# A change to a kernel

A Trainium2 kernel in Tile for eight cores. Each change is traced through the code before it is run; then its result is given, and at the end why.

## The inputs

From the reference program:

~~~python
kernel_name = 'mk_xattn_ffn_d1_seqx_r4_f2c84f'
~~~

The reference program's inputs, by name, type and shape, before any split over the cores:

~~~text
x: bfloat16 [1, 2048, 256]
ctx_768: bfloat16 [1, 1601, 192]
L0_xattn_Wq: bfloat16 [256, 1024]
L0_xattn_Wk: bfloat16 [192, 1024]
L0_xattn_Wv: bfloat16 [192, 1024]
L0_xattn_Wo: bfloat16 [1024, 256]
L0_xattn_bo: bfloat16 [256]
L0_ffn_router_w: bfloat16 [8, 256]
L0_ffn_w1: bfloat16 [8, 256, 1024]
L0_ffn_b1: bfloat16 [8, 1024]
L0_ffn_w2: bfloat16 [8, 1024, 256]
L0_ffn_b2: bfloat16 [8, 256]
~~~

## The kernel

This version passes the check below.

~~~python
from concourse import mybir
import concourse.bass as bass
from concourse.masks import make_identity
F32 = mybir.dt.float32
BF = mybir.dt.bfloat16
I32 = mybir.dt.int32
AF = mybir.ActivationFunctionType
ALU = mybir.AluOpType
AX = mybir.AxisListType
SEQ, D, NK, DC = 2048, 256, 1601, 192
NE, HID = 8, 1024
CAP = 513
NKT = 13
GROUPS = [list(range(8))]
W8 = ("core_a", "core_b", "hbm")
def input_shard_spec():
    return {
        "L0_xattn_Wq": (None, W8),
        "L0_xattn_Wk": (None, W8),
        "L0_xattn_Wv": (None, W8),
    }
def kernel(tc, ins, outs):
    nc = tc.nc
    x = ins["x"].rearrange("b s d -> (b s) d")
    ctx = ins["ctx_768"].rearrange("b s d -> (b s) d")
    out = outs[0].rearrange("b s d -> (b s) d")
    with tc.sbuf_pool(name="const", bufs=1) as cp, \
            tc.sbuf_pool(name="work", bufs=2) as wp, \
            tc.sbuf_pool(name="pp", bufs=10) as ppool, \
            tc.psum_pool(name="ps_s", bufs=2) as ps_s, \
            tc.psum_pool(name="ps_o", bufs=1) as ps_o, \
            tc.psum_pool(name="ps_m", bufs=2) as ps_m:
        xin = cp.tile([128, 4, D], BF, name="xin")
        cin = cp.tile([128, NKT, DC], BF, name="cin")
        cv = ctx[0:1536, :].rearrange("(p n) d -> p n d", n=12)
        wq = cp.tile([128, 2, 128], BF, name="wq")
        wk = cp.tile([96, 2, 128], BF, name="wk")
        wv = cp.tile([96, 2, 128], BF, name="wv")
        for g in range(2):
            nc.sync.dma_start(out=xin[:, 2 * g:2 * g + 2, :], in_=x[256 * g:256 * g + 256, :].rearrange("(n p) d -> p n d", p=128))
        nc.scalar.dma_start(out=cin[:, 0:4, :], in_=cv[:, 0:4, :])
        nc.scalar.dma_start(out=wk[:], in_=ins["L0_xattn_Wk"].rearrange("(k p) m -> p k m", p=96))
        nc.sync.dma_start(out=wq[:], in_=ins["L0_xattn_Wq"].rearrange("(k p) m -> p k m", p=128))
        nc.scalar.dma_start(out=wv[:], in_=ins["L0_xattn_Wv"].rearrange("(k p) m -> p k m", p=96))
        pid_sp = nc.sync.partition_id()
        xo = cp.tile([128, 2, D], BF, name="xo")
        nc.sync.dma_start(out=cin[:, 4:12, :], in_=cv[:, 4:12, :])
        nc.sync.dma_start(out=xo[:], in_=x.rearrange("(h t) d -> t h d", h=2)[bass.ds(pid_sp * 128, 128), :, :])
        nc.sync.dma_start(out=cin[0:65, 12, :], in_=ctx[1536:1601, :])
        bo = cp.tile([128, D], BF, name="bo")
        nc.sync.dma_start(out=bo[:], in_=ins["L0_xattn_bo"][:].partition_broadcast(128))
        rw = cp.tile([8, D], BF, name="rw")
        nc.sync.dma_start(out=rw[:], in_=ins["L0_ffn_router_w"][:, :])
        b1r = cp.tile([64, 128], BF, name="b1r")
        nc.sync.dma_start(out=b1r[:], in_=ins["L0_ffn_b1"].rearrange("e (j p) -> (e j) p", p=128))
        b2 = cp.tile([8, D], BF, name="b2")
        nc.sync.dma_start(out=b2[:], in_=ins["L0_ffn_b2"][:, :])
        wo = cp.tile([128, 8, D], BF, name="wo")
        nc.sync.dma_start(out=wo[:], in_=ins["L0_xattn_Wo"].rearrange("(r p) d -> p r d", p=128))
        w1 = cp.tile([128, NE, 2, HID], BF, name="w1")
        w2 = cp.tile([128, NE, 8, D], BF, name="w2")
        wz = cp.tile([128, 512], BF, name="wz")
        nc.vector.memset(wz[:], 0.0)
        ident = cp.tile([128, 128], BF, name="ident")
        make_identity(nc, ident[:])
        ones = cp.tile([128, 128], BF, name="ones")
        nc.vector.memset(ones[:], 1.0)
        ebase = cp.tile([128, 1], F32, name="ebase")
        nc.vector.memset(ebase[:], 2.718281828459045)
        mhalf = cp.tile([128, 1], F32, name="mhalf")
        nc.vector.memset(mhalf[:], -0.5)
        hones = cp.tile([128, 2], BF, name="hones")
        nc.vector.memset(hones[:], 0.0)
        nc.vector.memset(hones[0:64, 0:1], 1.0)
        nc.vector.memset(hones[64:128, 1:2], 1.0)
        msk = cp.tile([128, 128], BF, name="msk")
        hsel = msk[:].rearrange("p (a b) -> p a b", a=2)[:, :, 0]
        kTt = cp.tile([128, 128], BF, name="kTt")
        kx = cp.tile([128, 32], BF, name="kx")
        gate = cp.tile([1, 2], BF, name="gate")
        def pool_consts():
            nc.gpsimd.memset(msk[:], 0.0)
            for hd in range(2):
                m3 = msk[:, hd * 64:hd * 64 + 64]
                for c in range(4):
                    nc.gpsimd.affine_select(out=m3, in_=m3, compare_op=ALU.not_equal, fill=1.0, base=-(32 * c + hd),
                                            pattern=[[0, 64]], channel_multiplier=1)
            nc.gpsimd.memset(kTt[:], 0.0)
            nc.gpsimd.memset(kx[:], 0.0)
            nc.gpsimd.iota(io[:], pattern=[[1, NT]], base=1, channel_multiplier=0)
        def load_weights():
            nc.sync.dma_start(out=gate[:, 0:1], in_=yall[1][0:1, 0, 0, 0:1])
            for e in range(NE):
                nc.sync.dma_start(out=w1[:, e], in_=ins["L0_ffn_w1"][e].rearrange("(k p) m -> p k m", p=128))
        def load_w2():
            nc.sync.dma_start(out=gate[:, 1:2], in_=oall[0][0:1, 0, 0:1])
            for e in range(NE):
                nc.sync.dma_start(out=w2[:, e], in_=ins["L0_ffn_w2"][e].rearrange("(k p) m -> p k m", p=128))
        def layernorm(tiles, outs_, tag):
            ln_apply(ln_stats(tiles, tag), tiles, outs_, tag)
        def ln_stats(tiles, tag):
            n = len(tiles)
            st = wp.tile([128, n, 6], F32, name=tag + "st")
            mv = wp.tile([128, n, 2], F32, name=tag + "mv")
            for i, t in enumerate(tiles):
                nc.vector.bn_stats(st[:, i, :], t)
            for i, t in enumerate(tiles):
                nc.vector.bn_aggr(mv[:, i, :], st[:, i, :])
            return mv
        def ln_rstd(mv, n, tag):
            ve = wp.tile([128, n], F32, name=tag + "ve")
            nc.vector.tensor_scalar(ve[:], mv[:, :, 1], 1e-5, None, op0=ALU.add)
            r = wp.tile([128, n], F32, name=tag + "r")
            nc.gpsimd.tensor_tensor(r[:], ve[:], mhalf[:].to_broadcast([128, n]), op=ALU.pow)
            return r
        def ln_apply(mv, tiles, outs_, tag, r=None):
            r = ln_rstd(mv, len(tiles), tag) if r is None else r
            for i, (t, o) in enumerate(zip(tiles, outs_)):
                nc.vector.tensor_scalar(o, t, mv[:, i, 0:1], r[:, i:i + 1], op0=ALU.subtract, op1=ALU.mult)
        cT = cp.tile([96, 2, NK], BF, name="cT")
        kT = cp.tile([128, 1536], BF, name="kT")
        v = cp.tile([128, 12, 128], BF, name="v")
        vt = cp.tile([128, 64], BF, name="vt")
        vx = cp.tile([128, 128], BF, name="vx")
        QT = cp.tile([128, SEQ], BF, name="QT")
        y1 = cp.tile([128, 4, D], BF, name="y1")
        yT = cp.tile([128, 2, 512], BF, name="yT")
        yo = cp.tile([128, 2, D], BF, name="yo")
        yoT = cp.tile([128, 2, 2, 128], BF, name="yoT")
        yall = [cp.tile([128, 8, 2, 128], BF, name=f"yall{h}") for h in range(2)]
        def ctx_ta(g):
            tiles = list(range(4 * g, min(4 * g + 4, NKT)))
            k0 = g * 512
            kn = min(512, NK - k0)
            pt = ps_m.tile([96, 2, 512], BF, name="m")
            for k in range(2):
                for i, t in enumerate(tiles):
                    n = min(128, NK - t * 128)
                    nc.tensor.transpose(pt[:, k, i * 128:i * 128 + n], cin[:n, t, k * 96:k * 96 + 96], ident[:n, :n])
            if g == 0:
                nc.scalar.copy(cT[:, :, 0:512], pt[:])
            else:
                nc.vector.tensor_copy(cT[:, :, k0:k0 + kn], pt[:, :, 0:kn])
        def ctx_kb(g):
            k0 = g * 512
            kn = min(512, NK - k0)
            pk = ps_m.tile([128, 512], F32, name="m")
            for k in range(2):
                nc.tensor.matmul(pk[:, 0:kn], lhsT=wk[:, k, :], rhs=cT[:, k, k0:k0 + kn], start=(k == 0), stop=(k == 1))
            if g == 0:
                nc.scalar.copy(kT[:, k0:k0 + kn], pk[:, 0:kn])
            elif g < 3:
                nc.vector.tensor_copy(kT[:, k0:k0 + kn], pk[:, 0:kn])
            else:
                for hd in range(2):
                    r = slice(hd * 64, hd * 64 + 64)
                    nc.vector.tensor_copy(kTt[r, r], pk[r, 0:64])
                    nc.vector.tensor_copy(kx[r, hd:hd + 1], pk[r, 64:65])
        def ctx_v(g):
            if g < 3:
                pv = ps_m.tile([128, 4, 128], F32, name="m")
                for i in range(4):
                    c0 = g * 512 + i * 128
                    for k in range(2):
                        nc.tensor.matmul(pv[:, i, :], lhsT=cT[:, k, c0:c0 + 128], rhs=wv[:, k, :], start=(k == 0), stop=(k == 1))
                nc.vector.tensor_copy(v[:, 4 * g:4 * g + 4, :], pv[:])
            else:
                pv = ps_m.tile([128, 64], F32, name="m")
                for hd in range(2):
                    for k in range(2):
                        nc.tensor.matmul(pv[hd * 64:hd * 64 + 64, :], lhsT=cT[:, k, 1536:1600],
                                         rhs=wv[:, k, hd * 64:hd * 64 + 64], start=(k == 0), stop=(k == 1))
                nc.vector.tensor_copy(vt[:], pv[:])
        def ctx_vx():
            px = ps_m.tile([128, 128], F32, name="m")
            for k in range(2):
                nc.tensor.matmul(px[:], lhsT=cT[:, k, 1600:1601].to_broadcast([96, 128]), rhs=wv[:, k, :], start=(k == 0), stop=(k == 1))
            nc.vector.tensor_tensor(vx[:], px[:], msk[:], op=ALU.mult)
        def q_first(warm):
            pt = ps_m.tile([128, 2, 512], BF, name="m")
            for i in range(4):
                for k in range(2):
                    nc.tensor.transpose(pt[:, k, i * 128:i * 128 + 128], y1[:, i, k * 128:k * 128 + 128], ident[:])
            nc.vector.tensor_copy(yT[:], pt[:])
            warm(2)
            pq = ps_m.tile([128, 512], F32, name="m")
            for k in range(2):
                nc.tensor.matmul(pq[:], lhsT=wq[:, k, :], rhs=yT[:, k, :], start=(k == 0), stop=(k == 1))
            nc.vector.tensor_copy(QT[:, 0:512], pq[:])
            warm(2)
        own = {}
        def own_ln():
            own["mv"] = ln_stats([xo[:, h, :] for h in range(2)], "ln1o")
            own["r"] = ln_rstd(own["mv"], 2, "ln1o")
        def own_ap():
            ln_apply(own["mv"], [xo[:, h, :] for h in range(2)], [yo[:, h, :] for h in range(2)], "ln1o", r=own["r"])
        def own_t():
            pt = ps_m.tile([128, 2, 2, 128], BF, name="m")
            for h in range(2):
                for k in range(2):
                    nc.tensor.transpose(pt[:, h, k, :], yo[:, h, k * 128:k * 128 + 128], ident[:])
            nc.vector.tensor_copy(yoT[:], pt[:])
            for h in range(2):
                with tc.collective(replica_groups=GROUPS, shared_outs=[yall[h][:]], sems=1) as cc:
                    (recv,) = cc.sems
                    inc = cc.remote_dma_broadcast_einops(yall[h][:].rearrange("p r k i -> p r (k i)"), yoT[:, h].rearrange("p k i -> p (k i)"),
                                                         remote_sem=recv, repeat="R p f -> S p R f")
                    cc.wait_inc(recv, inc, acquire=[yall[h][:]])
            load_weights()
        def q_rest(c):
            pq = ps_m.tile([128, 512], F32, name="m")
            r0 = 4 * (c % 2)
            for k in range(2):
                nc.tensor.matmul(pq[:], lhsT=wq[:, k, :], rhs=yall[c // 2][:, r0:r0 + 4, k, :], start=(k == 0), stop=(k == 1))
            nc.vector.tensor_copy(QT[:, c * 512:c * 512 + 512], pq[:])
        OT = cp.tile([128, SEQ], BF, name="OT")
        oall = [cp.tile([128, 8, 128], BF, name=f"oall{h}") for h in range(2)]
        px_ = cp.tile([128, 512], BF, name="px_")
        NS = 13
        p_t, p_all, od, acc_t = {}, {}, {}, {}
        POOL_T = {0: (2, 4, 7, 9), 1: (1, 3, 6, 8), 2: (1, 3, 6, 8), 3: (1, 3, 6, 8)}
        raw = set()
        def psum_add(c, t, p):
            a = acc_t.setdefault(c, [None, None])
            if t == 0:
                a[1] = p
                raw.add(id(p))
                return
            w = 1 if t in POOL_T[c] else 0
            eng = (nc.vector, nc.gpsimd)[w]
            if a[w] is None:
                a[w] = p
                raw.add(id(p))
                return
            if id(a[w]) in raw:
                raw.discard(id(a[w]))
                n = wp.tile([128, 2, 512], BF, name=f"acc{w}")
            else:
                n = a[w]
            eng.tensor_tensor(n[:], a[w][:], p[:], op=ALU.add)
            a[w] = n
            if t == 11 and c < 3:
                nc.vector.tensor_tensor(a[0][:], a[0][:], a[1][:], op=ALU.add)
                a.pop()
        def qk(i):
            c, t = divmod(i, NS)
            qs = slice(c * 512, c * 512 + 512)
            p = ppool.tile([128, 2, 512], BF, name="p")
            s = ps_s.tile([128, 2, 512], F32, name="s")
            if dummy.get(i):
                nc.tensor.matmul(s[:, 0, 0:dummy[i]], lhsT=wz[:, 0:128], rhs=wz[:, 0:dummy[i]], start=True, stop=True)
            if t < 12:
                for hd in range(2):
                    for kh in range(2):
                        k0 = t * 128 + kh * 64
                        nc.tensor.matmul(s[kh * 64:kh * 64 + 64, hd, :], lhsT=kT[hd * 64:hd * 64 + 64, k0:k0 + 64],
                                         rhs=QT[hd * 64:hd * 64 + 64, qs], start=True, stop=True)
                nc.scalar.activation(p[:], s[:], AF.Exp, scale=0.125)
            else:
                nc.tensor.matmul(s[:, 0, :], lhsT=kTt[:], rhs=QT[:, qs], start=True, stop=True)
                nc.scalar.activation(p[:, 0, :], s[:, 0, :], AF.Exp, scale=0.125)
            p_t[i] = p_all[i] = p
        dummy = {0: 512, 1: 512}
        def key_last():
            s = ps_s.tile([128, 512], F32, name="s")
            for c in range(4):
                nc.tensor.matmul(s[32 * c:32 * c + 32, :], lhsT=kx[:], rhs=QT[:, c * 512:c * 512 + 512], start=True, stop=True)
            nc.scalar.activation(px_[:], s[:], AF.Exp, scale=0.125)
        fin_at = {}
        def av(i, i_slot):
            c, t = divmod(i, NS)
            p = p_t.pop(i)
            if t == 0:
                od[c] = ps_o.tile([128, 2, 512], F32, name="o")
            o = od[c]
            if t < 12:
                for kh in range(2):
                    for hd in range(2):
                        r = slice(kh * 64, kh * 64 + 64)
                        nc.tensor.matmul(o[hd * 64:hd * 64 + 64, kh, :], lhsT=v[r, t, hd * 64:hd * 64 + 64], rhs=p[r, hd, :],
                                         start=(t == 0), stop=False, skip_group_check=True)
                return
            xr = slice(32 * c, 32 * c + 32)
            d = ps_m.tile([128, 4, 2], F32, name="m")
            qb = [slice(j * 128, j * 128 + 128) for j in range(4)]
            def den_acc(a):
                for j in range(4):
                    for hd in range(2):
                        nc.tensor.matmul(d[:, j, hd:hd + 1], lhsT=a[:, hd, qb[j]], rhs=ones[:, 0:1], start=False, stop=False,
                                         skip_group_check=True)
            for j in range(4):
                nc.tensor.matmul(d[:, j, :], lhsT=px_[xr, qb[j]], rhs=hsel[xr, :], start=True, stop=False, skip_group_check=True,
                                 tile_position=(32 * c, 0))
            if len(acc_t[c]) == 2:
                den_acc(acc_t[c][1])
            nc.tensor.matmul(o[:, 0, :], lhsT=vx[xr, :], rhs=px_[xr, :], start=False, stop=True, skip_group_check=True,
                             tile_position=(32 * c, 0))
            den_acc(acc_t[c][0])
            for hd in range(2):
                r = slice(hd * 64, hd * 64 + 64)
                nc.tensor.matmul(o[r, hd, :], lhsT=vt[r, :], rhs=p[r, 0, :], start=False, stop=True, skip_group_check=True)
            for j in range(4):
                nc.tensor.matmul(d[:, j, :], lhsT=p[:, 0, qb[j]], rhs=hones[:], start=False, stop=True, skip_group_check=True)
            def sum_o():
                t0 = wp.tile([128, 512], F32, name="t0")
                nc.vector.tensor_copy(t0[:], o[:, 0, :])
                nc.vector.tensor_tensor(t0[:], t0[:], o[:, 1, :], op=ALU.add)
                return t0
            def recip():
                rd = wp.tile([128, 8], F32, name="rd")
                nc.vector.reciprocal(rd[:], d[:].rearrange("p a b -> p (a b)"))
                nc.gpsimd.tensor_scalar(okt[:, c, 0, :], rd[:], 1e-25, None, op0=ALU.is_ge)
                nc.gpsimd.tensor_scalar(okt[:, c, 1, :], rd[:], 1e25, None, op0=ALU.is_le)
                rb = wp.tile([128, 8], BF, name="rb")
                nc.vector.tensor_copy(rb[:], rd[:])
                return rb
            if c < 3:
                rb = recip()
                t0 = sum_o()
                fin_at[i_slot + 2] = lambda: finish(c, rb, t0)
            else:
                t0 = wp.tile([128, 512], F32, name="t0")
                nc.scalar.copy(t0[:], o[:, 0, :])
                rb = recip()
                nc.vector.tensor_tensor(t0[:], t0[:], o[:, 1, :], op=ALU.add)
                finish(c, rb, t0)
        def finish(c, rb, t0):
            pr = ps_m.tile([128, 4, 128], F32, name="m")
            for j in range(4):
                for hd in range(2):
                    nc.tensor.matmul(pr[hd * 64:hd * 64 + 64, j, :], lhsT=rb[:, 2 * j + hd:2 * j + hd + 1].to_broadcast([128, 64]), rhs=ident[:], start=True, stop=True)
            nc.vector.tensor_tensor(OT[:, c * 512:c * 512 + 512], t0[:], pr[:].rearrange("p a b -> p (a b)"), op=ALU.mult)
            if c % 2 == 1:
                exchange(c // 2)
        okt = cp.tile([128, 4, 2, 8], F32, name="okt")
        fP = cin[:].rearrange("p a b -> p (a b)")[:, 0:1602]
        fPT = cp.tile([128, 13, 128], BF, name="fPT")
        fP2 = cp.tile([128, 2], BF, name="fP2")
        fPL = cp.tile([2, 128], BF, name="fPL")
        def attention_with_max(h):
            for hd in range(2):
                r = slice(hd * 64, hd * 64 + 64)
                for qt in range(8):
                    q = slice(h * 1024 + qt * 128, h * 1024 + qt * 128 + 128)
                    sa = ps_s.tile([128, 2, 512], F32, name="s")
                    sb = ps_s.tile([128, 2, 512], F32, name="s")
                    for b in range(3):
                        nc.tensor.matmul((sa, sa, sb)[b][:, b % 2, :], lhsT=QT[r, q], rhs=kT[r, b * 512:b * 512 + 512], start=True, stop=True)
                    nc.tensor.matmul(sb[:, 1, 0:64], lhsT=QT[r, q], rhs=kTt[r, r], start=True, stop=True)
                    nc.tensor.matmul(sb[:, 1, 64:65], lhsT=QT[r, q], rhs=kx[r, hd:hd + 1], start=True, stop=True)
                    sbf = sb[:].rearrange("p a b -> p (a b)")[:, 0:577]
                    mx = wp.tile([128, 2], F32, name="fmx")
                    nc.vector.reduce_max(mx[:, 0:1], sa[:].rearrange("p a b -> p (a b)"), axis=AX.X)
                    nc.vector.reduce_max(mx[:, 1:2], sbf, axis=AX.X)
                    nb = wp.tile([128, 1], F32, name="fnb")
                    nc.vector.tensor_tensor(nb[:], mx[:, 0:1], mx[:, 1:2], op=ALU.max)
                    nc.vector.tensor_scalar(nb[:], nb[:], -0.125, None, op0=ALU.mult)
                    ss = wp.tile([128, 2], F32, name="fss")
                    nc.scalar.activation(fP[:, 0:1024], sa[:].rearrange("p a b -> p (a b)"), AF.Exp, scale=0.125, bias=nb[:], accum_out=ss[:, 0:1])
                    nc.scalar.activation(fP[:, 1024:1601], sbf, AF.Exp, scale=0.125, bias=nb[:], accum_out=ss[:, 1:2])
                    rs = wp.tile([128, 1], F32, name="frs")
                    nc.vector.tensor_tensor(rs[:], ss[:, 0:1], ss[:, 1:2], op=ALU.add)
                    nc.vector.reciprocal(rs[:], rs[:])
                    nc.vector.tensor_scalar(fP[:, 0:1601], fP[:, 0:1601], rs[:], None, op0=ALU.mult)
                    nc.vector.memset(fP2[:], 0.0)
                    nc.vector.tensor_copy(fP2[:, hd:hd + 1], fP[:, 1600:1601])
                    for b in range(3):
                        pt = ps_m.tile([128, 4, 128], BF, name="m")
                        for i in range(4):
                            nc.tensor.transpose(pt[:, i, :], fP[:, (4 * b + i) * 128:(4 * b + i) * 128 + 128], ident[:])
                        nc.vector.tensor_copy(fPT[:, 4 * b:4 * b + 4, :], pt[:])
                    pt = ps_m.tile([128, 2, 128], BF, name="m")
                    nc.tensor.transpose(pt[r, 0, :], fP[:, 1536:1600], ident[:])
                    nc.tensor.transpose(pt[0:2, 1, :], fP2[:], ident[:])
                    nc.vector.tensor_copy(fPT[r, 12, :], pt[r, 0, :])
                    nc.vector.tensor_copy(fPL[:], pt[0:2, 1, :])
                    po = ps_m.tile([128, 128], F32, name="m")
                    for t in range(12):
                        nc.tensor.matmul(po[r, :], lhsT=v[:, t, r], rhs=fPT[:, t, :], start=(t == 0), stop=False)
                    nc.tensor.matmul(po[r, :], lhsT=vt[r, :], rhs=fPT[r, 12, :], start=False, stop=False)
                    nc.tensor.matmul(po[r, :], lhsT=vx[0:2, r], rhs=fPL[:], start=False, stop=True)
                    nc.vector.tensor_copy(OT[r, q], po[r, :])
        def exchange(h, first=True):
            src = OT[:, h * 1024:h * 1024 + 1024].rearrange("p (s f) -> p s f", s=8)
            with tc.collective(replica_groups=GROUPS, shared_outs=[oall[h][:]], sems=1) as cc:
                (recv,) = cc.sems
                inc = cc.remote_dma_broadcast_einops(oall[h][:], src, remote_sem=recv, rearrange="R p S f -> S p R f")
                cc.wait_inc(recv, inc, acquire=[oall[h][:]])
            if h == 0 and first:
                load_w2()
        x1 = [cp.tile([128, D], F32, name=f"x1_{h}") for h in range(2)]
        y2 = [cp.tile([128, D], BF, name=f"y2_{h}") for h in range(2)]
        y2T = [cp.tile([128, 2, 128], BF, name=f"y2T_{h}") for h in range(2)]
        sc = [cp.tile([128, 8], F32, name=f"sc_{h}") for h in range(2)]
        G = [cp.tile([128, 8, 8], F32, name=f"G_{h}") for h in range(2)]
        exs, ln2, ln2r = {}, {}, {}
        def post_a(h):
            pw = ps_m.tile([128, D], F32, name="m")
            for r in range(8):
                nc.tensor.matmul(pw[:], lhsT=oall[h][:, r, :], rhs=wo[:, r, :], start=(r == 0), stop=(r == 7))
            nc.vector.tensor_tensor(x1[h][:], pw[:], xb[:, h, :], op=ALU.add)
            ln2[h] = ln_stats([x1[h][:]], "ln2")
            ln2r[h] = ln_rstd(ln2[h], 1, "ln2")
        def post_a2(h):
            ln_apply(ln2[h], [x1[h][:]], [y2[h][:]], "ln2", r=ln2r[h])
        def post_b(h):
            pt = ps_m.tile([128, 2, 128], BF, name="m")
            for k in range(2):
                nc.tensor.transpose(pt[:, k, :], y2[h][:, k * 128:k * 128 + 128], ident[:])
            nc.vector.tensor_copy(y2T[h][:], pt[:])
        def post_c(h):
            pl = ps_m.tile([128, 8], F32, name="m")
            for k in range(2):
                nc.tensor.matmul(pl[:], lhsT=y2T[h][:, k, :], rhs=rwT[:, k, :], start=(k == 0), stop=(k == 1))
            mx = wp.tile([128, 1], F32, name="mx")
            nc.vector.reduce_max(mx[:], pl[:], axis=AX.X)
            lg = wp.tile([128, 8], F32, name="lg")
            nc.vector.tensor_scalar(lg[:], pl[:], mx[:], None, op0=ALU.subtract)
            ex = wp.tile([128, 8], F32, name="ex")
            nc.gpsimd.tensor_tensor(ex[:], ebase[:].to_broadcast([128, 8]), lg[:], op=ALU.pow)
            exs[h] = ex
        def post_d(h):
            ex = exs[h]
            sm = wp.tile([128, 1], F32, name="sm")
            nc.vector.reduce_sum(sm[:], ex[:], axis=AX.X)
            rs = wp.tile([128, 1], F32, name="rs")
            nc.vector.reciprocal(rs[:], sm[:])
            nc.vector.tensor_scalar(sc[h][:], ex[:], rs[:], None, op0=ALU.mult)
            with tc.collective(replica_groups=GROUPS, shared_outs=[G[h][:]], sems=1) as cc:
                (recv,) = cc.sems
                inc = cc.remote_dma_broadcast_einops(G[h][:], sc[h][:], remote_sem=recv, repeat="R p e -> S p R e")
                cc.wait_inc(recv, inc, acquire=[G[h][:]])
        hp0 = cp.tile([128, NE, 8, 128], BF, name="hp0")
        ye1 = cin[:].rearrange("p a b -> p (a b)")[:, 0:NE * D].rearrange("p (e d) -> p e d", d=D)
        ye0 = cp.tile([128, NE, D], BF, name="ye0")
        def ffn1_pre(g):
            e, jj = divmod(g, 2)
            ph = ps_m.tile([128, 4, 128], F32, name="m")
            for i in range(4):
                j = jj * 4 + i
                for k in range(2):
                    nc.tensor.matmul(ph[:, i, :], lhsT=w1[:, e, k, j * 128:j * 128 + 128], rhs=y2T[0][:, k, :],
                                     start=(k == 0), stop=(k == 1))
            nc.vector.tensor_tensor(hp0[:, e, jj * 4:jj * 4 + 4, :], ph[:],
                                    b1[:, e, jj * 4:jj * 4 + 4].unsqueeze(2).to_broadcast([128, 4, 128]), op=ALU.add)
        def gelu0(e):
            nc.scalar.activation(hp0[:, e], hp0[:, e], AF.Gelu)
            return hp0[:, e]
        def ffn1(e, hf=1):
            ph = ps_s.tile([128, 8, 128], F32, name="s")
            for j in range(8):
                for k in range(2):
                    nc.tensor.matmul(ph[:, j, :], lhsT=w1[:, e, k, j * 128:j * 128 + 128], rhs=y2T[hf][:, k, :],
                                     start=(k == 0), stop=(k == 1))
            h = hp0[:, e]
            for j in range(8):
                nc.scalar.activation(h[:, j, :], ph[:, j, :], AF.Gelu, bias=b1[:, e, j:j + 1])
            return h
        def ffn2(e, h):
            py = ps_m.tile([128, D], F32, name="m")
            for j in range(8):
                nc.tensor.matmul(py[:], lhsT=h[:, j, :], rhs=w2[:, e, j, :], start=(j == 0), stop=(j == 7))
            return py
        def small_consts():
            pt = ps_m.tile([128, 128], BF, name="m")
            nc.tensor.transpose(pt[:, 0:64], b1r[:], ident[0:64, 0:64])
            for k in range(2):
                nc.tensor.transpose(pt[:, 64 + 8 * k:72 + 8 * k], rw[:, k * 128:k * 128 + 128], ident[0:8, 0:8])
            nc.vector.tensor_copy(b1[:].rearrange("p a b -> p (a b)"), pt[:, 0:64])
            nc.vector.tensor_copy(rwT[:].rearrange("p a b -> p (a b)"), pt[:, 64:80])
            for h in range(2):
                nc.gpsimd.tensor_tensor(xb[:, h, :], xo[:, h, :], bo[:], op=ALU.add)
            nc.vector.tensor_scalar(iof[:], io[:], 1.0 / (NT + 1), None, op0=ALU.mult)
        b1 = cp.tile([128, NE, 8], F32, name="b1")
        rwT = cp.tile([128, 2, 8], BF, name="rwT")
        xb = cp.tile([128, 2, D], F32, name="xb")
        tha2 = cp.tile([128, 8, 2], F32, name="tha2")
        tha = tha2[:, :, 0]
        def threshold():
            ge = wp.tile([128, 16], F32, name="ge")
            for h in range(2):
                nc.vector.tensor_copy(ge[:, h * 8:h * 8 + 8].unsqueeze(2), G[h][:, :, bass.ds(pid_v, 1)])
            base = zero
            cur = ge
            m = zero
            for it in range(NR):
                cm = wp.tile([128, NT, 16], BF, name="cm")
                nc.vector.scalar_tensor_tensor(cm[:], cur[:].unsqueeze(1).to_broadcast([128, NT, 16]), m[:],
                                               iof[:].unsqueeze(2).to_broadcast([128, NT, 16]), op0=ALU.subtract, op1=ALU.is_ge)
                nxt = wp.tile([128, 16], F32, name="cur")
                nc.vector.tensor_scalar(nxt[:], cur[:], m[:], float(NT + 1), op0=ALU.subtract, op1=ALU.mult)
                yield
                pc = ps_m.tile([128, NT], F32, name="m")
                for f in range(16):
                    nc.tensor.matmul(pc[:], lhsT=ones[:], rhs=cm[:, :, f], start=(f == 0), stop=(f == 15))
                cd = wp.tile([128, NT], F32, name="cd")
                m = wp.tile([128, 1], F32, name="mm")
                nc.vector.tensor_scalar(cd[:], pc[:], float(CAP) - 0.5, None, op0=ALU.is_ge, op1=ALU.add, accum_out=m[:])
                cur = nxt
                nb = wp.tile([128, 1], F32, name="base")
                nc.vector.scalar_tensor_tensor(nb[:], m[:], STEPS[it], base[:], op0=ALU.mult, op1=ALU.add)
                base = nb
            lo = base
            tl = wp.tile([128, 2], F32, name="tl")
            nc.vector.tensor_reduce(tl[:, 1:2], okt[:].rearrange("p a b c -> p (a b c)"), axis=AX.X, op=ALU.min)
            nc.vector.tensor_copy(tl[:, 0:1], lo[:])
            with tc.collective(replica_groups=GROUPS, shared_outs=[tha2[:]], sems=1) as cc:
                (recv,) = cc.sems
                inc = cc.remote_dma_broadcast_einops(tha2[:], tl[:], remote_sem=recv, repeat="R p e -> S p R e")
                cc.wait_inc(recv, inc, acquire=[tha2[:]])
        guard = cp.tile([1, 1], I32, name="guard")
        def guard_flag():
            g1 = wp.tile([128, 1], F32, name="gd")
            nc.vector.tensor_reduce(g1[:], tha2[:, :, 1], axis=AX.X, op=ALU.min)
            g2 = wp.tile([128, 1], BF, name="gdb")
            nc.vector.tensor_copy(g2[:], g1[:])
            pg = ps_m.tile([1, 1], F32, name="m")
            nc.tensor.matmul(pg[:], lhsT=g2[:], rhs=ones[:, 0:1], start=True, stop=True)
            nc.vector.tensor_scalar(guard[:], pg[:], 127.5, None, op0=ALU.is_ge)
        def redo_with_max():
            for h in range(2):
                attention_with_max(h)
                exchange(h, first=False)
            for h in range(2):
                post_a(h)
                post_a2(h)
                post_b(h)
                post_c(h)
                post_d(h)
            for _ in threshold():
                pass
            for h in range(2):
                ye = (ye0, ye1)[h]
                for e in range(NE):
                    nc.vector.tensor_copy(ye[:, e, :], ffn2(e, ffn1(e, h))[:])
                gates_b(h, gates_a(h, NE), ye, NE)
                output(h)
        fin = [cp.tile([128, D], BF, name=f"fin_{h}") for h in range(2)]
        finall = [yall[h][:].rearrange("p r k i -> p r (k i)") for h in range(2)]
        def gates_a(h, n):
            gt = wp.tile([128, 8], F32, name="gt")
            nc.vector.tensor_tensor(gt[:], sc[h][:], tha, op=ALU.is_ge)
            nc.vector.tensor_tensor(gt[:], gt[:], sc[h][:], op=ALU.mult)
            gb = wp.tile([128, 8], BF, name="gb")
            nc.vector.tensor_copy(gb[:], gt[:])
            dg = wp.tile([128, n, 128], BF, name="dg")
            for e in range(n):
                nc.vector.tensor_scalar(dg[:, e, :], ident[:], gt[:, e:e + 1], None, op0=ALU.mult)
            return gt, gb, dg
        def gates_b(h, g, ye, n):
            gt, gb, dg = g
            pt = ps_m.tile([8, 128], BF, name="m")
            nc.tensor.transpose(pt[:], gb[:], ident[:])
            gT = wp.tile([8, 128], BF, name="gT")
            nc.vector.tensor_copy(gT[:], pt[:])
            pb = ps_m.tile([128, D], F32, name="m")
            for e in range(n):
                nc.tensor.matmul(pb[:], lhsT=dg[:, e, :], rhs=ye[:, e, :], start=(e == 0), stop=False)
            nc.tensor.matmul(pb[:], lhsT=gT[:], rhs=b2[:], start=False, stop=True)
            o = fin[h] if n == NE else wp.tile([128, D], F32, name="facc")
            nc.vector.tensor_tensor(o[:], pb[:], x1[h][:], op=ALU.add)
            return o
        def output(h):
            with tc.collective(replica_groups=GROUPS, shared_outs=[finall[h]], sems=1) as cc:
                (recv,) = cc.sems
                inc = cc.remote_dma_broadcast_einops(finall[h], fin[h][:], remote_sem=recv, repeat="R p f -> S p R f")
                cc.wait_inc(recv, inc, acquire=[finall[h]])
            nc.sync.dma_start(out=out[h * 1024:h * 1024 + 1024, :].rearrange("(r p) d -> p r d", p=128), in_=finall[h])
        pid_v = nc.vector.partition_id()
        NT, NR = 48, 4
        STEPS = [float(NT + 1) ** -(i + 1) for i in range(NR)]
        io = cp.tile([128, NT], I32, name="io")
        iof = cp.tile([128, NT], F32, name="iof")
        zero = cp.tile([128, 1], F32, name="zero")
        nc.vector.memset(zero[:], 0.0)
        before = {
            0: [lambda: ctx_ta(1)],
            1: [lambda: ctx_kb(1), own_ap],
            2: [lambda: ctx_ta(2)],
            3: [own_t],
            4: [lambda: ctx_kb(2), lambda: ctx_v(0)],
            5: [lambda: ctx_ta(3)],
            6: [lambda: ctx_v(1)],
            7: [lambda: ctx_kb(3), lambda: ctx_v(3)],
            8: [lambda: ctx_v(2)],
            9: [ctx_vx],
            11: [lambda: q_rest(1)],
            12: [lambda: q_rest(2)],
            14: [lambda: q_rest(3)],
            16: [key_last],
            26: [small_consts],
            34: [lambda: post_a(0)],
            36: [lambda: post_a2(0)],
            38: [lambda: post_b(0)],
            40: [lambda: post_c(0)],
            44: [lambda: post_d(0)],
            **{41 + 2 * g: [lambda g=g: ffn1_pre(g)] for g in range(5)},
        }
        av_at = {}
        for c in range(4):
            slot, n = c * NS + (8, 8, 5, 5)[c], 0
            for t in range(NS):
                i = c * NS + t
                s_ = max(slot, i + (8 if c == 0 else 2), 18 if i == 12 else i + 3 if t == 12 and c < 3 else 0)
                n = n + 1 if s_ == slot else 1
                slot = s_
                av_at.setdefault(slot, []).append(i)
                if n == 2:
                    slot, n = slot + 1, 0
        N = 4 * NS
        E = mybir.EngineType
        with tc.manual_schedule(engines={E.PE, E.Activation, E.DVE, E.Pool, E.SP}):
            def warm(n):
                for _ in range(n):
                    w = ps_s.tile([128, 512], F32, name="s")
                    nc.tensor.matmul(w[:], lhsT=wz[:, 0:128], rhs=wz[:], start=True, stop=True)
            warm(7)
            x4 = [xin[:, i, :] for i in range(4)]
            mv, r0 = [], []
            for g in range(2):
                mv.append(ln_stats(x4[2 * g:2 * g + 2], f"ln1{g}"))
                r0.append(ln_rstd(mv[g], 2, f"ln1{g}"))
            pool_consts()
            ctx_ta(0)
            warm(2)
            for g in range(2):
                ln_apply(mv[g], x4[2 * g:2 * g + 2], [y1[:, 2 * g + i, :] for i in range(2)], f"ln1{g}", r=r0[g])
            ctx_kb(0)
            warm(2)
            q_first(warm)
            own_ln()
            for i in range(max(av_at) + 1):
                if i < NS:
                    qk(i)
                for f in before.get(i, []):
                    f()
                if i in fin_at:
                    fin_at[i]()
                if NS <= i < N:
                    qk(i)
                late = 48 <= i
                if late and 1 <= i <= N and (i - 1) % NS != 12:
                    psum_add((i - 1) // NS, (i - 1) % NS, p_all[i - 1])
                for j in av_at.get(i, []):
                    av(j, i)
                if not late and 1 <= i <= N and (i - 1) % NS != 12:
                    psum_add((i - 1) // NS, (i - 1) % NS, p_all[i - 1])
            h0, h1 = {}, {}
            def w1_0(e):
                h0[e] = ffn1(e, 0)
            def w1_1(e):
                h1[e] = ffn1(e, 1)
            def w2_0(e):
                nc.vector.tensor_copy(ye0[:, e, :], ffn2(e, h0[e])[:])
            def w2_1(e):
                nc.vector.tensor_copy(ye1[:, e, :], ffn2(e, h1[e])[:])
            thr = threshold()
            def thr_step():
                next(thr, None)
            for e in range(2):
                h0[e] = gelu0(e)
            ffn1_pre(5)
            w1_0(4)
            h0[2] = gelu0(2)
            ffn1_pre(6)
            ffn1_pre(7)
            w2_0(0)
            w1_0(5)
            w2_0(1)
            post_a(1)
            h0[3] = gelu0(3)
            w1_0(6)
            post_a2(1)
            w2_0(2)
            post_b(1)
            w1_1(0)
            post_c(1)
            w2_0(3)
            w1_0(7)
            w2_0(4)
            post_d(1)
            w1_1(1)
            w2_0(5)
            thr_step()
            w1_1(2)
            thr_step()
            w2_0(6)
            w1_1(3)
            thr_step()
            w2_0(7)
            w1_1(4)
            thr_step()
            w2_1(0)
            w1_1(5)
            thr_step()
            w2_1(1)
            w1_1(6)
            w2_1(2)
            w1_1(7)
            g0 = gates_a(0, NE)
            w2_1(3)
            gates_b(0, g0, ye0, NE)
            output(0)
            g1 = gates_a(1, 6)
            w2_1(4)
            w2_1(5)
            acc = gates_b(1, g1, ye1, 6)
            for e in range(6, NE):
                py = ffn2(e, h1[e])
                o = fin[1] if e == NE - 1 else acc
                nc.vector.scalar_tensor_tensor(o[:], py[:], g1[0][:, e:e + 1], acc[:], op0=ALU.mult, op1=ALU.add)
            guard_flag()
            output(1)
            ok = nc.values_load(guard[0:1, 0:1], min_val=0, max_val=1)
            with tc.If(ok == 0):
                redo_with_max()
~~~

## The check

Each version is built for the chip and then run in the instruction-level simulator with its race detector on. The run must end, and the outputs must be finite and agree with the reference within bounds. A version can fail by a data race, a semaphore race, a deadlock, NaN or inf, wrong values, a read of memory that it has not written, or a refusal by the build. The simulator fills memory that was never written with NaN and refuses most reads of bytes that still belong to an earlier tile. Tile gives a tile its slot at its first write; tiles of one tag take their slots in the order in which the code first writes them, while other ready work may be reordered; a deadlock over slots is found when the kernel is built.

## Change 1, to the kernel above

~~~diff
--- before.py
+++ after.py
@@ -218,7 +218,7 @@
         px_ = cp.tile([128, 512], BF, name="px_")
         NS = 13
         p_t, p_all, od, acc_t = {}, {}, {}, {}
-        POOL_T = {0: (2, 4, 7, 9), 1: (1, 3, 6, 8), 2: (1, 3, 6, 8), 3: (1, 3, 6, 8)}
+        POOL_T = {0: (1, 4, 6, 8), 1: (1, 3, 6, 8), 2: (1, 3, 6, 8), 3: (1, 3, 6, 8)}
         raw = set()
         def psum_add(c, t, p):
             a = acc_t.setdefault(c, [None, None])
@@ -585,8 +585,8 @@
             8: [lambda: ctx_v(2)],
             9: [ctx_vx],
             11: [lambda: q_rest(1)],
-            12: [lambda: q_rest(2)],
-            14: [lambda: q_rest(3)],
+            19: [lambda: q_rest(2)],
+            20: [lambda: q_rest(3)],
             16: [key_last],
             26: [small_consts],
             34: [lambda: post_a(0)],
@@ -601,7 +601,7 @@
             slot, n = c * NS + (8, 8, 5, 5)[c], 0
             for t in range(NS):
                 i = c * NS + t
-                s_ = max(slot, i + (8 if c == 0 else 2), 18 if i == 12 else i + 3 if t == 12 and c < 3 else 0)
+                s_ = (8, 9, 10, 11, 12, 12, 13, 14, 14, 15, 16, 17, 18)[t] if c == 0 else max(slot, i + 2, i + 3 if t == 12 and c < 3 else 0)
                 n = n + 1 if s_ == slot else 1
                 slot = s_
                 av_at.setdefault(slot, []).append(i)
~~~

### Trace

1. The hunks in order.
 - `POOL_T[0]` goes from `(2, 4, 7, 9)` to `(1, 4, 6, 8)`. It touches tags `acc0`, `acc1` and `p` (10 slots).
 - `before`: `q_rest(2)` moves from slot 12 to 19 and `q_rest(3)` from 14 to 20. They touch tag `m`, `yall[1]`, and `QT` columns 1024:1536 and 1536:2048.
 - `av_at` for c = 0 becomes a fixed list, 8, 9, 10, 11, 12, 12, 13, 14, 14, 15, 16, 17, 18. It touches `p`, `v`, `vt`, `vx`, `px_` and tags `o` and `m`.

2. Does the Pool accumulation stay whole for c = 0? At t=0, `a[1] = p` is marked raw. At t=1, w=1: `id(a[1])` is in raw, so a new `acc1` receives p0+p1. At t=2, `a[0]` is None and becomes p2; t=3 makes `acc0` = p2+p3. Pool then adds t = 4, 6, 8 and Vector adds 5, 7, 9, 10, 11. At t=11 the line `nc.vector.tensor_tensor(a[0][:], a[0][:], a[1][:], op=ALU.add)` merges the pair, and `a.pop()` leaves one entry. All twelve tiles are counted once; the operands are bf16 SBUF tiles, which Pool can access.

3. Do the ten `p` slots still rotate? `qk(i)` needs the slot of i-10.
 - qk(10) at slot 10 needs p0: av at 8, add at slot 2.
 - qk(14) needs p4: av at 12.
 - qk(15) needs p5: av at 12.
 - qk(18) needs p8: av at 14.
 - qk(22) needs p12: av at 18.
 Every release is issued in an earlier slot, so no cycle forms here.

4. Are the values that `av` reads ready? `ctx_v(0)` is at 4, `ctx_v(1)` at 6, `ctx_v(2)` at 8, `ctx_v(3)` at 7, `ctx_vx` at 9. First uses are t=0 at slot 8, t=4 at 12, t=8 at 14, and `vt`/`vx` at 18. Each follows its writer. For c = 1 the slot counter restarts at 13 + 8 = 21; `o` has one buffer, and `sum_o` for c = 0 reads it at slot 18, before the first write of the next `o` at 21.

5. Does `m` (two buffers) jam around slots 18 to 20? Slot 18 takes `d`, read by `recip()` in the same slot. Slot 19 takes `pq` for `q_rest(2)`, copied at once. Slot 20 takes `pq` for `q_rest(3)`, copied at once, then `pr` in `finish(0)`. Each is consumed before the second tile after it, so the tag keeps moving.

6. Who reads `QT` columns 1024:2048, and when? `qk` for c = 2 begins at i = 26 and for c = 3 at i = 39, both after slots 19 and 20. The other early reader is `key_last`, still at `16: [key_last]`. The dict order is immaterial, since `before.get(i, [])` looks up by i. Its loop is `for c in range(4): nc.tensor.matmul(s[32 * c:32 * c + 32, :], lhsT=kx[:], rhs=QT[:, c * 512:c * 512 + 512], ...)`. For c = 2 and 3 it reads `QT[:, 1024:1536]` and `QT[:, 1536:2048]`.

7. Has anything filled those columns by slot 16? The writers of `QT` are `q_first` (0:512), `q_rest(1)` at slot 11 (512:1024), `q_rest(2)` at slot 19 and `q_rest(3)` at slot 20. `QT` is a `const` tile with one buffer, and there is no memset on it. The later writes cannot serve the earlier read: in program order they are writes after the read, and `manual_schedule` names PE and DVE, so no reordering may put them first. Formerly 12 and 14 both preceded 16.

8. What follows from the read? Columns 1024:2048 are unwritten and hold the simulator's NaN. `kx` contracts over all 128 partitions, with zeros in most columns, and zero times NaN is NaN. If the read were let through, rows 64:128 of `s`, then of `px_` through Exp, would become NaN. Chunk 0 takes only `px_[0:32]`, so c = 0 and 1 stay clean; c = 2 and 3 would take NaN into `o` and `d`. The comparisons in `okt` might then send the run to `redo_with_max`, which could rewrite the output, but that does not undo the read of unwritten bytes.

9. Remaining place: `q_rest` reads `yall[1]` after `wait_inc` from `own_t` at slot 3; a later read only widens that margin. `output` reuses `yall` long afterwards.

10. Weighing: rotation, accumulation and slot use close. The read in `key_last` of half of `QT` before its writers is certain on every schedule and on every core, and comes before any NaN could reach an output. The forecast is a failure by reading never-written memory, with NaN on the way as its visible form.

Verdict before the run: it reads memory that it has not written, or goes out of bounds (chance of passing: 3 in 100).

### Result

The version read memory that it had not written, or went out of bounds.

~~~text
concourse.bass_interp.WorkerFailure: Worker process crashed during simulation: 1 (exit code 1), 2 (exit code 1), 3 (exit code 1), 4 (exit code 1), 5 (exit code 1), 6 (exit code 1), 7 (exit code 1), 8 (exit code 1)
Worker 1 raised RuntimeError: Attempt to read data for sbuf tensor QT_167 (id: 34) accessed memory that's uninitialized
(The other workers' errors are in this exception's `raised`, and on stderr.)
~~~

## Trying a fix

Step 7 found this fault: the message's QT is what `key_last` reads at slot 16, before `q_rest(2)` at 19 and `q_rest(3)` at 20. The repair must delay rows 64:128 of `px_` alone, since `av(12)` at 18 needs `px_[0:32]`; splitting `key_last` keeps every moved slot.

~~~diff
--- before.py
+++ after.py
@@ -262,9 +262,10 @@
             p_t[i] = p_all[i] = p
         dummy = {0: 512, 1: 512}
-        def key_last():
+        def key_last(c0):
             s = ps_s.tile([128, 512], F32, name="s")
-            for c in range(4):
+            kr = slice(32 * c0, 32 * c0 + 64)
+            for c in range(c0, c0 + 2):
                 nc.tensor.matmul(s[32 * c:32 * c + 32, :], lhsT=kx[:], rhs=QT[:, c * 512:c * 512 + 512], start=True, stop=True)
-            nc.scalar.activation(px_[:], s[:], AF.Exp, scale=0.125)
+            nc.scalar.activation(px_[kr, :], s[kr, :], AF.Exp, scale=0.125)
         fin_at = {}
         def av(i, i_slot):
@@ -588,5 +589,6 @@
             19: [lambda: q_rest(2)],
             20: [lambda: q_rest(3)],
-            16: [key_last],
+            16: [lambda: key_last(0)],
+            21: [lambda: key_last(2)],
             26: [small_consts],
             34: [lambda: post_a(0)],
~~~

At slot 16 only `QT` columns 0:1024 are read, all written by slot 11; at 21 the other half follows `q_rest(3)`. Each Exp reads just the 64 rows its two matmuls wrote. Rows 64:128 of `px_` are first needed by chunk 2, after 26. The new risk is one more `s` tile between `qk(20)` and `qk(21)`, which is consumed at once and adds no PSUM. The moved `av` slots keep their order with `p`, `o` and `m`, so a hidden second fault seems unlikely. Chance of passing: 91 in 100.

The patched version passed the check.

The run confirms that the split `key_last` removes the early read, with the `POOL_T` row, the `av` list and slots 19 and 20 all kept. No hunk was tested alone, and the patched version was not run on a chip. The patch cures the fault and gives up no part of the change; it costs one more `s` tile and one more Exp. Putting `q_rest(2)` and `q_rest(3)` before slot 16 would mend it too, but undo their move.

## Why change 1 failed

The deciding rule comes from the code: the writes stand after the read in program order, so no wait can supply the data. Before the change, slots 12 and 14 protected the read at 16.

A chip would be harmed too (not run): `px_` rows 64:128 would come from whatever SBUF held, and chunks 2 and 3 take those rows as their last key in `o` and `d`.

The trace in hindsight. The forecast was right. Steps 6 and 7 decided it.

Step 10 is false in "with NaN on the way as its visible form": the run reported the read itself, and no NaN. The NaN path of step 8 was therefore not shown by the run.

Step 7's remark that `manual_schedule` forbids reordering is not needed; the write-after-read order suffices without it.

The patched version keeps the `POOL_T` row, the fixed `av` list and slots 19 and 20, and its pass agrees with the slots counted in steps 2 to 5 for the hunks taken together.

To carry over. When a producer is moved later in a slot table, list every reader of its buffer, including a one-off that loops over all blocks such as `key_last`, and compare the earliest reader's slot with the new one.
